# A change to a kernel

A Trainium2 kernel in raw Bass. Each change is traced through the code before it is run; then its result is given, and at the end why.

## The inputs

The reference program's inputs, by name, type and shape:

~~~text
dense_ctx: float32 [1024, 16]
ids: int32 [1024, 32]
tbl_0: float32 [125000, 64]
tbl_1: float32 [1000, 64]
tbl_2: float32 [125000, 64]
tbl_3: float32 [12500, 64]
tbl_4: float32 [125000, 64]
tbl_5: float32 [12500, 64]
tbl_6: float32 [1250, 64]
tbl_7: float32 [1000, 64]
tbl_8: float32 [12500, 64]
tbl_9: float32 [1000, 64]
tbl_10: float32 [12500, 64]
tbl_11: float32 [1000, 64]
tbl_12: float32 [12500, 64]
tbl_13: float32 [1250, 64]
tbl_14: float32 [1250, 64]
tbl_15: float32 [12500, 64]
tbl_16: float32 [12500, 64]
tbl_17: float32 [1000, 64]
tbl_18: float32 [12500, 64]
tbl_19: float32 [1250, 64]
tbl_20: float32 [1250, 64]
tbl_21: float32 [1000, 64]
tbl_22: float32 [1250, 64]
tbl_23: float32 [1250, 64]
tbl_24: float32 [1250, 64]
tbl_25: float32 [1250, 64]
tbl_26: float32 [1000, 64]
tbl_27: float32 [1000, 64]
tbl_28: float32 [1000, 64]
tbl_29: float32 [1000, 64]
tbl_30: float32 [1000, 64]
tbl_31: float32 [1000, 64]
W_top1: float32 [512, 512]
b_top1: float32 [512]
W_top2: float32 [512, 256]
b_top2: float32 [256]
W_top3: float32 [256, 1]
L0_rec_W: float32 [496, 64, 64]
~~~

## The kernel

This version passes the check below.

~~~python
import concourse.bass as bass
from concourse import mybir
from contextlib import ExitStack
FP32 = mybir.dt.float32
INT32 = mybir.dt.int32
ALU = mybir.AluOpType
ACT = mybir.ActivationFunctionType
FP32R = mybir.dt.float32r
BATCH, FIELDS, DIM, DENSE = 1024, 32, 64, 16
PAIRS = FIELDS * (FIELDS - 1) // 2
HID1, HID2 = 512, 256
PART = 128
HALF = 512
HALVES = BATCH // HALF
TILES = BATCH // PART
LEVELS = FIELDS // 2
KT = 4
O1, O2 = HID1 // PART, HID2 // PART
TURNS = [[(i, m) for m in range((i + 1) // 2, LEVELS)] for i in reversed(range(FIELDS))]
FIRST = [sum(len(t) for t in TURNS[:n]) for n in range(FIELDS + 1)]
BLOCKS = [b for t in TURNS for b in t]
NB = len(BLOCKS)
GROUP = 4
GROUPS = NB // GROUP
GROUPS_PER_KT = GROUPS // KT
CHUNK = 4
LAG = 2
AHEAD = 4
LRING, PRING, ROWRING, XRING, RAWRING = 3, 5, 5, 3, 3
def pair_row(i, j):
    return i * (2 * FIELDS - i - 1) // 2 + j - i - 1
def chunks(n):
    return (len(TURNS[n]) + CHUNK - 1) // CHUNK
CHUNKS_BEFORE = [sum(chunks(k) for k in range(n)) for n in range(FIELDS + 1)]
def prepares_after(n, k):
    return n + 1 < FIELDS and k == max(0, len(TURNS[n]) - AHEAD)
def ring_uses():
    u, of_field, of_block = 2, [0, 1], []
    for n, turn in enumerate(TURNS):
        for k in range(len(turn)):
            of_block.append(u)
            u += 1
            if prepares_after(n, k) and n + 1 > 1:
                of_field.append(u)
                u += 1
    return of_field, of_block, u
FIELD_USE, BLOCK_USE, TOP_USE = ring_uses()
USER = {**{u: ("field", n) for n, u in enumerate(FIELD_USE)}, **{u: ("block", b) for b, u in enumerate(BLOCK_USE)}}
def group_after(b):
    done = b - LAG
    return done // GROUP if done >= 0 and done % GROUP == GROUP - 1 else None
def groups_left():
    return [g for g in range(GROUPS) if GROUP * g + GROUP - 1 + LAG >= NB]
def place(b):
    g = b // GROUP
    return g // GROUPS_PER_KT, 32 * (b % GROUP) + 2 * (g % GROUPS_PER_KT)
def top1_runs(n):
    runs = {}
    for b in range(FIRST[n], FIRST[n + 1]):
        i, m = BLOCKS[b]
        part, at = place(b)
        for two in range(2):
            if 2 * m + two > i:
                runs.setdefault((part, b % GROUP, two), []).append((at + two, pair_row(i, 2 * m + two)))
    return [(part, *rows[0], len(rows)) for (part, _, _), rows in runs.items()]
def build(nc, dense_ctx, ids, tables, W_top1, b_top1, W_top2, b_top2, W_top3, W, y):
    ctx = ExitStack()
    with ctx:
        def sb(name, shape, dt=FP32):
            return ctx.enter_context(nc.sbuf_tensor(name, shape, dt))
        def sem(name):
            return ctx.enter_context(nc.semaphore(name))
        ids_sb = sb("ids_sb", [PART, TILES, FIELDS], INT32)
        dense_sb = sb("dense_sb", [PART, TILES, DENSE])
        rows = sb("rows", [PART, ROWRING, TILES, 2, DIM])
        xT = sb("xT", [PART, LEVELS, BATCH])
        xsplit = sb("xsplit", [PART, XRING, 2, BATCH], FP32R)
        wraw = sb("wraw", [PART, RAWRING, LEVELS * PART])
        wsplit = sb("wsplit", [PART, 2, LEVELS * PART], FP32R)
        prod = sb("prod", [PART, PRING, BATCH])
        w1 = sb("w1", [PART, KT, HID1])
        w1d = sb("w1d", [DENSE, HID1])
        w2 = sb("w2", [PART, O1, HID2])
        w3 = sb("w3", [PART, O2])
        b1 = sb("b1", [PART, O1])
        b2 = sb("b2", [PART, O2])
        zT = sb("zT", [PART, KT, BATCH])
        denseT = sb("denseT", [DENSE, BATCH])
        ident = sb("ident", [PART, PART])
        pick = sb("pick", [PART, 62])
        h1T, h2T = xT[:, 0:O1, :], xT[:, O1:O1 + O2, :]
        ysb = xT[0:1, O1 + O2, :]
        ring = ctx.enter_context(nc.psum_tensor("ring", [PART, LRING, HALVES, HALF], FP32))
        zacc = ctx.enter_context(nc.psum_tensor("zacc", [PART, HALVES, HALF], FP32))
        ids_in = sem("ids_in")
        dense_in = sem("dense_in")
        consts_in = sem("consts_in")
        w1_in = sem("w1_in")
        w1_zeroed = sem("w1_zeroed")
        pads_zeroed = sem("pads_zeroed")
        w_in = [sem(f"w_in{r}") for r in range(RAWRING)]
        w_high = sem("w_high")
        w_low = sem("w_low")
        rows_in = [sem(f"rows_in{r}") for r in range(ROWRING)]
        ident_zeroed = sem("ident_zeroed")
        ident_made = sem("ident_made")
        pick_zeroed = sem("pick_zeroed")
        pick_made = sem("pick_made")
        rows_twice = sem("rows_twice")
        x_transposed = sem("x_transposed")
        x_high = sem("x_high")
        x_low = sem("x_low")
        x_ready = sem("x_ready")
        dense_transposed = sem("dense_transposed")
        dense_ready = sem("dense_ready")
        left_ready = sem("left_ready")
        prod_ready = sem("prod_ready")
        groups_summed = sem("groups_summed")
        z_ready = sem("z_ready")
        h1_summed = sem("h1_summed")
        h1_ready = sem("h1_ready")
        h2_summed = sem("h2_summed")
        h2_ready = sem("h2_ready")
        y_summed = sem("y_summed")
        y_ready = sem("y_ready")
        y_out = sem("y_out")
        W1_DMAS = sum(len(top1_runs(n)) for n in range(FIELDS))
        block = ctx.enter_context(nc.Block())
        @block.sync
        def _(sp):
            sp.dma_start(ids_sb[:, :, :], ids.rearrange("(t p) f -> p t f", p=PART)).then_inc(ids_in, 16)
            for n in range(1, FIELDS):
                i = FIELDS - 1 - n
                at = DIM * (1 - i % 2)
                if n - RAWRING >= 1:
                    sp.wait_ge(w_low, CHUNKS_BEFORE[n - RAWRING + 1])
                for two in range(2):
                    sp.dma_start(
                        wraw[DIM * two:DIM * two + DIM, n % RAWRING, at:at + n * DIM].rearrange("d (p e) -> d p e", e=DIM),
                        W[pair_row(i, i + 1):pair_row(i, i + 1) + n, :, :].rearrange("p d e -> d p e"),
                    ).then_inc(w_in[n % RAWRING], 16)
                if n == 1:
                    sp.dma_start(dense_sb[:, :, :], dense_ctx.rearrange("(t p) k -> p t k", p=PART)).then_inc(dense_in, 16)
                    sp.wait_ge(w1_zeroed, 1)
                for part, partition, row, count in top1_runs(n):
                    sp.dma_start(w1[partition:partition + 2 * (count - 1) + 1:2, part, :],
                                 W_top1[row:row + 2 * GROUP * (count - 1) + 1:2 * GROUP, :]).then_inc(w1_in, 16)
            sp.dma_start(w1d[:, :], W_top1[PAIRS:PAIRS + DENSE, :]).then_inc(consts_in, 16)
            sp.dma_start(w2[:, :, :], W_top2.rearrange("(k p) n -> p k n", p=PART)).then_inc(consts_in, 16)
            sp.dma_start(w3[:, :], W_top3.rearrange("(k p) n -> p (k n)", p=PART),
                         allow_slow_non_contiguous=True).then_inc(consts_in, 16)
            sp.dma_start(b1[:, :], b_top1.rearrange("(k p) -> p k", p=PART),
                         allow_slow_non_contiguous=True).then_inc(consts_in, 16)
            sp.dma_start(b2[:, :], b_top2.rearrange("(k p) -> p k", p=PART),
                         allow_slow_non_contiguous=True).then_inc(consts_in, 16)
            sp.wait_ge(y_ready, 1)
            sp.dma_start(y.rearrange("b n -> n b"), ysb).then_inc(y_out, 16)
            sp.wait_ge(y_out, 16)
        @block.gpsimd
        def _(pool):
            nc.gpsimd.memset(ident[:, :], 0.0).then_inc(ident_zeroed, 1)
            pool.wait_ge(ident_zeroed, 1)
            nc.gpsimd.affine_select(out=ident[:, :], in_=ident[:, :], compare_op=ALU.not_equal, fill=1.0,
                                    base=0, pattern=[[-1, PART]], channel_multiplier=1).then_inc(ident_made, 1)
            pool.wait_ge(ids_in, 16)
            for n in range(FIELDS):
                f = FIELDS - 1 - n
                if n >= ROWRING:
                    pool.wait_ge(x_transposed, n - ROWRING + 1)
                for t in range(TILES):
                    nc.gpsimd.indirect_dma_start(
                        rows[:, n % ROWRING, t, 0, :], None, tables[f][:, :],
                        bass.IndirectOffsetOnAxis(ap=ids_sb[:, t, f:f + 1], axis=0),
                    ).then_inc(rows_in[n % ROWRING], 16)
        @block.tensor
        def _(pe):
            def wait_ring(u):
                if u < LRING:
                    return
                kind, k = USER[u - LRING]
                if kind == "block":
                    pe.wait_ge(prod_ready, k + 1)
                else:
                    pe.wait_ge(x_low, k + 1)
                    pe.wait_ge(x_ready, k + 1)
            def transpose_field(n):
                u = FIELD_USE[n]
                pe.wait_ge(rows_twice, n + 1)
                wait_ring(u)
                for t in range(TILES):
                    at = PART * (t % (TILES // HALVES))
                    last = nc.tensor.transpose(ring[:, u % LRING, t // (TILES // HALVES), at:at + PART],
                                               rows[:, n % ROWRING, t, :, :].rearrange("p a d -> p (a d)"), ident[:, :])
                last.then_inc(x_transposed, 1)
            def sum_group(g):
                part, k = g // GROUPS_PER_KT, g % GROUPS_PER_KT
                pe.wait_ge(prod_ready, GROUP * g + GROUP)
                if k == 0 and part > 0:
                    pe.wait_ge(z_ready, part)
                for h in range(HALVES):
                    for q in range(GROUP):
                        last = nc.tensor.matmul(zacc[32 * q:32 * q + 32, h, :], pick[:, 30 - 2 * k:62 - 2 * k],
                                                prod[:, (GROUP * g + q) % PRING, HALF * h:HALF * h + HALF],
                                                start=(k == 0), stop=(k == GROUPS_PER_KT - 1), skip_group_check=True)
                last.then_inc(groups_summed, 1)
            pe.wait_ge(ident_made, 1)
            pe.wait_ge(dense_in, 16)
            for t in range(TILES):
                at = PART * (t % (TILES // HALVES))
                last = nc.tensor.transpose(zacc[0:DENSE, t // (TILES // HALVES), at:at + PART], dense_sb[:, t, :], ident[:, :])
            last.then_inc(dense_transposed, 1)
            transpose_field(0)
            transpose_field(1)
            pe.wait_ge(dense_ready, 1)
            pe.wait_ge(pads_zeroed, 1)
            pe.wait_ge(pick_made, 2)
            for n, turn in enumerate(TURNS):
                if turn:
                    pe.wait_ge(x_low, n + 1)
                for k in range(len(turn)):
                    b = FIRST[n] + k
                    u = BLOCK_USE[b]
                    if k % CHUNK == 0:
                        pe.wait_ge(w_low, CHUNKS_BEFORE[n] + k // CHUNK + 1)
                    wait_ring(u)
                    for part in range(2):
                        for h in range(HALVES):
                            last = nc.tensor.matmul(ring[:, u % LRING, h, :], wsplit[:, n % 2, PART * k:PART * k + PART],
                                                    xsplit[:, n % XRING, 1 - part, HALF * h:HALF * h + HALF],
                                                    start=(part == 0), stop=(part == 1))
                    last.then_inc(left_ready, 1)
                    if prepares_after(n, k) and n + 1 > 1:
                        transpose_field(n + 1)
                    g = group_after(b)
                    if g is not None:
                        sum_group(g)
            for g in groups_left():
                sum_group(g)
            pe.wait_ge(prod_ready, NB)
            pe.wait_ge(w1_in, 16 * W1_DMAS)
            pe.wait_ge(consts_in, 16 * 5)
            for o in range(O1):
                cols = slice(PART * o, PART * o + PART)
                if o >= LRING:
                    pe.wait_ge(h1_ready, o - LRING + 1)
                for h in range(HALVES):
                    at = slice(HALF * h, HALF * h + HALF)
                    nc.tensor.matmul(ring[:, o % LRING, h, :], w1d[:, cols], denseT[:, at], start=True, stop=False)
                    for k in range(KT):
                        if o == 0 and h == 0:
                            pe.wait_ge(z_ready, k + 1)
                        last = nc.tensor.matmul(ring[:, o % LRING, h, :], w1[:, k, cols], zT[:, k, at],
                                                start=False, stop=(k == KT - 1))
                last.then_inc(h1_summed, 1)
            for o in range(O2):
                for h in range(HALVES):
                    for k in range(O1):
                        if o == 0 and h == 0:
                            pe.wait_ge(h1_ready, max(k, 1) + 1)
                        last = nc.tensor.matmul(ring[:, (O1 + o) % LRING, h, :], w2[:, k, PART * o:PART * o + PART],
                                                h1T[:, k, HALF * h:HALF * h + HALF], start=(k == 0), stop=(k == O1 - 1))
                last.then_inc(h2_summed, 1)
            for k in range(O2):
                pe.wait_ge(h2_ready, k + 1)
                for h in range(HALVES):
                    last = nc.tensor.matmul(ring[0:1, (O1 + O2) % LRING, h, :], w3[:, k:k + 1],
                                            h2T[:, k, HALF * h:HALF * h + HALF], start=(k == 0), stop=(k == O2 - 1))
            last.then_inc(y_summed, 1)
        @block.vector
        def _(dve):
            nc.vector.memset(pick[:, :], 0.0).then_inc(pick_zeroed, 1)
            nc.vector.memset(wsplit[:, 1, 0:DIM].bitcast(FP32), 0.0).then_inc(pads_zeroed, 1)
            nc.vector.memset(w1[:, :, :], 0.0).then_inc(w1_zeroed, 1)
            dve.wait_ge(pick_zeroed, 1)
            nc.vector.memset(pick[0:DIM, 30:31], 1.0).then_inc(pick_made, 1)
            nc.vector.memset(pick[DIM:PART, 31:32], 1.0).then_inc(pick_made, 1)
            def weights_low(n, c):
                dve.wait_ge(w_high, n)
                i = FIELDS - 1 - n
                first = DIM * (1 - i % 2) if c == 0 else PART * CHUNK * c
                cols = slice(first, PART * min(len(TURNS[n]), CHUNK * (c + 1)))
                nc.vector.tensor_tensor(wsplit[DIM:PART, n % 2, cols], wraw[DIM:PART, n % RAWRING, cols],
                                        wsplit[DIM:PART, n % 2, cols].bitcast(FP32), ALU.subtract).then_inc(w_low, 1)
            def field_low(n):
                dve.wait_ge(x_high, n + 1)
                dve.wait_ge(x_ready, n + 1)
                u = FIELD_USE[n]
                nc.vector.tensor_tensor(xsplit[:, n % XRING, 1, :], ring[:, u % LRING, :, :].rearrange("p h c -> p (h c)"),
                                        xsplit[:, n % XRING, 0, :].bitcast(FP32), ALU.subtract).then_inc(x_low, 1)
            weights_low(1, 0)
            field_low(0)
            field_low(1)
            for n, turn in enumerate(TURNS):
                for k, (i, m) in enumerate(turn):
                    b = FIRST[n] + k
                    u = BLOCK_USE[b]
                    dve.wait_ge(left_ready, b + 1)
                    if k == 0:
                        dve.wait_ge(x_ready, n + 1)
                    if b >= PRING:
                        dve.wait_ge(groups_summed, (b - PRING) // GROUP + 1)
                    nc.vector.tensor_tensor(prod[:, b % PRING, :], ring[:, u % LRING, :, :].rearrange("p h c -> p (h c)"),
                                            xT[:, m, :], ALU.mult).then_inc(prod_ready, 1)
                    if n + 1 < FIELDS:
                        for c in range(chunks(n + 1)):
                            if k == min(CHUNK * c, len(turn) - 1):
                                weights_low(n + 1, c)
                    if n + 1 < FIELDS and n + 1 > 1 and k == min(max(0, len(turn) - AHEAD) + 1, len(turn) - 1):
                        field_low(n + 1)
        @block.scalar
        def _(act):
            def copy_rows(n):
                act.wait_ge(rows_in[n % ROWRING], 16 * TILES * (n // ROWRING + 1))
                nc.scalar.copy(rows[:, n % ROWRING, :, 1, :], rows[:, n % ROWRING, :, 0, :]).then_inc(rows_twice, 1)
            def copy_field(n):
                u = FIELD_USE[n]
                act.wait_ge(x_transposed, n + 1)
                if n >= XRING:
                    act.wait_ge(left_ready, FIRST[n - XRING + 1])
                flat = ring[:, u % LRING, :, :].rearrange("p h c -> p (h c)")
                nc.scalar.copy(xsplit[:, n % XRING, 0, :], flat).then_inc(x_high, 1)
                f = FIELDS - 1 - n
                half = slice(DIM * (f % 2), DIM * (f % 2) + DIM)
                nc.scalar.copy(xT[half, f // 2, :], flat[half, :]).then_inc(x_ready, 1)
            def weights_high(n):
                i = FIELDS - 1 - n
                act.wait_ge(w_in[n % RAWRING], 32 * ((n - 1) // RAWRING + 1 if n % RAWRING else n // RAWRING))
                if n > 2:
                    act.wait_ge(left_ready, FIRST[n - 1])
                cols = slice(DIM * (1 - i % 2), PART * len(TURNS[n]))
                nc.scalar.copy(wsplit[:, n % 2, cols], wraw[:, n % RAWRING, cols]).then_inc(w_high, 1)
            def copy_part(g):
                part = g // GROUPS_PER_KT
                act.wait_ge(groups_summed, g + 1)
                nc.scalar.copy(zT[:, part, :], zacc[:, :, :].rearrange("p h c -> p (h c)")).then_inc(z_ready, 1)
            weights_high(1)
            act.wait_ge(dense_transposed, 1)
            nc.scalar.copy(denseT[:, :], zacc[0:DENSE, :, :].rearrange("p h c -> p (h c)")).then_inc(dense_ready, 1)
            copy_rows(0)
            copy_field(0)
            copy_rows(1)
            copy_field(1)
            for n, turn in enumerate(TURNS):
                if turn and n + 1 < FIELDS:
                    weights_high(n + 1)
                    copy_rows(n + 1)
                for k in range(len(turn)):
                    if prepares_after(n, k) and n + 1 > 1:
                        copy_field(n + 1)
                    g = group_after(FIRST[n] + k)
                    if g is not None and g % GROUPS_PER_KT == GROUPS_PER_KT - 1:
                        copy_part(g)
            copy_part(GROUPS - 1)
            act.wait_ge(consts_in, 16 * 5)
            for o in range(O1):
                act.wait_ge(h1_summed, o + 1)
                nc.scalar.activation(h1T[:, o, :], ring[:, o % LRING, :, :].rearrange("p h c -> p (h c)"), ACT.Relu,
                                     bias=b1[:, o:o + 1]).then_inc(h1_ready, 1)
            for o in range(O2):
                act.wait_ge(h2_summed, o + 1)
                nc.scalar.activation(h2T[:, o, :], ring[:, (O1 + o) % LRING, :, :].rearrange("p h c -> p (h c)"), ACT.Relu,
                                     bias=b2[:, o:o + 1]).then_inc(h2_ready, 1)
            act.wait_ge(y_summed, 1)
            nc.scalar.copy(ysb, ring[0:1, (O1 + O2) % LRING, :, :].rearrange("p h c -> p (h c)")).then_inc(y_ready, 1)
TABLES = [f"tbl_{f}" for f in range(FIELDS)]
INPUTS = ["dense_ctx", "ids", *TABLES, "W_top1", "b_top1", "W_top2", "b_top2", "W_top3", "L0_rec_W"]
def kernel(**inputs):
    import numpy as np
    import concourse.bacc as bacc
    from concourse.bass_utils import run_bass_kernel_spmd
    nc = bacc.Bacc("TRN2", target_bir_lowering=False, num_devices=1)
    arrays, aps = {}, {}
    for name in INPUTS:
        a = np.ascontiguousarray(inputs[name])
        arrays[f"in_{name}"] = a
        aps[name] = nc.dram_tensor(f"in_{name}", a.shape, mybir.dt.from_np(a.dtype), kind="ExternalInput").ap()
    y = nc.dram_tensor("out_y", (BATCH, 1), FP32, kind="ExternalOutput").ap()
    build(nc, aps["dense_ctx"], aps["ids"], [aps[t] for t in TABLES], aps["W_top1"], aps["b_top1"],
          aps["W_top2"], aps["b_top2"], aps["W_top3"], aps["L0_rec_W"], y)
    r = run_bass_kernel_spmd(nc, [arrays], core_ids=[0])
    return r.results[0]["out_y"]
~~~

## The check

Each version is built for the chip and then run in the instruction-level simulator with its race detector on. The run must end, and the outputs must be finite and agree with the reference within bounds. A version can fail by a data race, a semaphore race, a deadlock, NaN or inf, wrong values, a read of memory that it has not written, or a refusal by the build. The simulator fills memory that was never written with NaN and refuses most reads of bytes that still belong to an earlier tile. The race detector takes semaphore waits and drains, with what follows from them, as order. Queue order serves between TensorE's matmuls and transposes, except in the row-tile case below; on another engine it does not order a compute instruction's write after an earlier compute instruction's read, whatever the distance. It also counts as data races, when nothing orders them, two engines on one PSUM bank and 32-partition quadrant, reads included; two matmuls from different row tiles of one tiling mode into one bank and quadrant; and two Pool instructions in which different Q7 cores both read or both write the same 16 partitions, the cores being counted from each operand's start partition. A wait on an engine's compute instruction covers its earlier compute instructions. Most reads of SBUF or PSUM bytes last written under another tensor's name are refused, padding included.

## Change 1, to the kernel above

~~~diff
--- before.py
+++ after.py
@@ -24,31 +24,37 @@
 GROUPS = NB // GROUP
 GROUPS_PER_KT = GROUPS // KT
 CHUNK = 4
-LAG = 2
+LAG = 3
+POOL_FROM = 24
 AHEAD = 4
-LRING, PRING, ROWRING, XRING, RAWRING = 3, 5, 5, 3, 3
+LRING, PRING, ROWRING, XRING, RAWRING = 3, 8, 4, 3, 2
 def pair_row(i, j):
     return i * (2 * FIELDS - i - 1) // 2 + j - i - 1
 def chunks(n):
     return (len(TURNS[n]) + CHUNK - 1) // CHUNK
+def weights_chunk(n, c, size=CHUNK):
+    first = DIM * (n % 2) if c == 0 else PART * size * c
+    return slice(first, PART * min(len(TURNS[n]), size * (c + 1)))
 CHUNKS_BEFORE = [sum(chunks(k) for k in range(n)) for n in range(FIELDS + 1)]
-def prepares_after(n, k):
-    return n + 1 < FIELDS and k == max(0, len(TURNS[n]) - AHEAD)
+def group_after(b):
+    done = b - LAG
+    return done // GROUP if done >= 0 and done % GROUP == GROUP - 1 else None
+def prepared_after(n):
+    late = max(0, len(TURNS[n]) - AHEAD)
+    return max([k for k in range(late + 1) if group_after(FIRST[n] + k) is not None][-1:] or [late])
+PREPARED_AFTER = [None] + [prepared_after(n) for n in range(1, FIELDS - 1)] + [None]
 def ring_uses():
     u, of_field, of_block = 2, [0, 1], []
     for n, turn in enumerate(TURNS):
         for k in range(len(turn)):
             of_block.append(u)
             u += 1
-            if prepares_after(n, k) and n + 1 > 1:
+            if k == PREPARED_AFTER[n]:
                 of_field.append(u)
                 u += 1
     return of_field, of_block, u
 FIELD_USE, BLOCK_USE, TOP_USE = ring_uses()
 USER = {**{u: ("field", n) for n, u in enumerate(FIELD_USE)}, **{u: ("block", b) for b, u in enumerate(BLOCK_USE)}}
-def group_after(b):
-    done = b - LAG
-    return done // GROUP if done >= 0 and done % GROUP == GROUP - 1 else None
 def groups_left():
     return [g for g in range(GROUPS) if GROUP * g + GROUP - 1 + LAG >= NB]
 def place(b):
@@ -101,6 +107,7 @@
         w_in = [sem(f"w_in{r}") for r in range(RAWRING)]
         w_high = sem("w_high")
         w_low = sem("w_low")
+        w_low_pool = sem("w_low_pool")
         rows_in = [sem(f"rows_in{r}") for r in range(ROWRING)]
         ident_zeroed = sem("ident_zeroed")
         ident_made = sem("ident_made")
@@ -132,8 +139,11 @@
             for n in range(1, FIELDS):
                 i = FIELDS - 1 - n
                 at = DIM * (1 - i % 2)
-                if n - RAWRING >= 1:
-                    sp.wait_ge(w_low, CHUNKS_BEFORE[n - RAWRING + 1])
+                old = n - RAWRING
+                if old >= POOL_FROM:
+                    sp.wait_ge(w_low_pool, old - POOL_FROM + 1)
+                elif old >= 1:
+                    sp.wait_ge(w_low, CHUNKS_BEFORE[old + 1])
                 for two in range(2):
                     sp.dma_start(
                         wraw[DIM * two:DIM * two + DIM, n % RAWRING, at:at + n * DIM].rearrange("d (p e) -> d p e", e=DIM),
@@ -163,8 +173,19 @@
             nc.gpsimd.affine_select(out=ident[:, :], in_=ident[:, :], compare_op=ALU.not_equal, fill=1.0,
                                     base=0, pattern=[[-1, PART]], channel_multiplier=1).then_inc(ident_made, 1)
             pool.wait_ge(ids_in, 16)
+            def weights_low(n):
+                pool.wait_ge(w_high, n)
+                cols = weights_chunk(n, 0, LEVELS)
+                nc.gpsimd.tensor_tensor(wsplit[DIM:PART, n % 2, cols], wraw[DIM:PART, n % RAWRING, cols],
+                                        wsplit[DIM:PART, n % 2, cols].bitcast(FP32), ALU.subtract).then_inc(w_low_pool, 1)
+            def gathered(n):
+                pool.wait_ge(rows_in[n % ROWRING], 16 * TILES * (n // ROWRING + 1))
             for n in range(FIELDS):
                 f = FIELDS - 1 - n
+                if n - ROWRING >= POOL_FROM:
+                    gathered(n - 1)
+                    weights_low(n - ROWRING)
+                    pool.wait_ge(w_low_pool, n - ROWRING - POOL_FROM + 1)
                 if n >= ROWRING:
                     pool.wait_ge(x_transposed, n - ROWRING + 1)
                 for t in range(TILES):
@@ -172,6 +193,9 @@
                         rows[:, n % ROWRING, t, 0, :], None, tables[f][:, :],
                         bass.IndirectOffsetOnAxis(ap=ids_sb[:, t, f:f + 1], axis=0),
                     ).then_inc(rows_in[n % ROWRING], 16)
+            gathered(FIELDS - 1)
+            for n in range(FIELDS - ROWRING, FIELDS):
+                weights_low(n)
         @block.tensor
         def _(pe):
             def wait_ring(u):
@@ -220,7 +244,9 @@
                 for k in range(len(turn)):
                     b = FIRST[n] + k
                     u = BLOCK_USE[b]
-                    if k % CHUNK == 0:
+                    if n >= POOL_FROM and k == 0:
+                        pe.wait_ge(w_low_pool, n - POOL_FROM + 1)
+                    if n < POOL_FROM and k % CHUNK == 0:
                         pe.wait_ge(w_low, CHUNKS_BEFORE[n] + k // CHUNK + 1)
                     wait_ring(u)
                     for part in range(2):
@@ -229,7 +255,7 @@
                                                     xsplit[:, n % XRING, 1 - part, HALF * h:HALF * h + HALF],
                                                     start=(part == 0), stop=(part == 1))
                     last.then_inc(left_ready, 1)
-                    if prepares_after(n, k) and n + 1 > 1:
+                    if k == PREPARED_AFTER[n]:
                         transpose_field(n + 1)
                     g = group_after(b)
                     if g is not None:
@@ -276,9 +302,7 @@
             nc.vector.memset(pick[DIM:PART, 31:32], 1.0).then_inc(pick_made, 1)
             def weights_low(n, c):
                 dve.wait_ge(w_high, n)
-                i = FIELDS - 1 - n
-                first = DIM * (1 - i % 2) if c == 0 else PART * CHUNK * c
-                cols = slice(first, PART * min(len(TURNS[n]), CHUNK * (c + 1)))
+                cols = weights_chunk(n, c)
                 nc.vector.tensor_tensor(wsplit[DIM:PART, n % 2, cols], wraw[DIM:PART, n % RAWRING, cols],
                                         wsplit[DIM:PART, n % 2, cols].bitcast(FP32), ALU.subtract).then_inc(w_low, 1)
             def field_low(n):
@@ -301,11 +325,11 @@
                         dve.wait_ge(groups_summed, (b - PRING) // GROUP + 1)
                     nc.vector.tensor_tensor(prod[:, b % PRING, :], ring[:, u % LRING, :, :].rearrange("p h c -> p (h c)"),
                                             xT[:, m, :], ALU.mult).then_inc(prod_ready, 1)
-                    if n + 1 < FIELDS:
+                    if n + 1 < POOL_FROM:
                         for c in range(chunks(n + 1)):
                             if k == min(CHUNK * c, len(turn) - 1):
                                 weights_low(n + 1, c)
-                    if n + 1 < FIELDS and n + 1 > 1 and k == min(max(0, len(turn) - AHEAD) + 1, len(turn) - 1):
+                    if k == PREPARED_AFTER[n]:
                         field_low(n + 1)
         @block.scalar
         def _(act):
@@ -324,7 +348,7 @@
                 nc.scalar.copy(xT[half, f // 2, :], flat[half, :]).then_inc(x_ready, 1)
             def weights_high(n):
                 i = FIELDS - 1 - n
-                act.wait_ge(w_in[n % RAWRING], 32 * ((n - 1) // RAWRING + 1 if n % RAWRING else n // RAWRING))
+                act.wait_ge(w_in[n % RAWRING], 32 * ((n - 1) // RAWRING + 1))
                 if n > 2:
                     act.wait_ge(left_ready, FIRST[n - 1])
                 cols = slice(DIM * (1 - i % 2), PART * len(TURNS[n]))
@@ -345,7 +369,7 @@
                     weights_high(n + 1)
                     copy_rows(n + 1)
                 for k in range(len(turn)):
-                    if prepares_after(n, k) and n + 1 > 1:
+                    if k == PREPARED_AFTER[n]:
                         copy_field(n + 1)
                     g = group_after(FIRST[n] + k)
                     if g is not None and g % GROUPS_PER_KT == GROUPS_PER_KT - 1:
~~~

### Trace

1. Hunks in order.
- Constants: LAG 3, POOL_FROM 24, PRING 8, ROWRING 4, RAWRING 2. `weights_chunk` and `PREPARED_AFTER` are new, and `ring_uses` uses the latter. This alters the shapes of `prod`, `rows` and `wraw`.
- New semaphore `w_low_pool`.
- SP: the `wraw` reuse wait moves to `w_low_pool` for old >= 24.
- Pool: new `weights_low` (writes `wsplit`, reads `wraw`) and `gathered`, in the gather loop and in a tail.
- PE: waits on `w_low_pool` for n >= 24, and the transpose position changes.
- DVE: `weights_chunk`; `weights_low` only for n+1 < 24; `field_low` at `PREPARED_AFTER`.
- ACT: new `w_in` count; `copy_field` position.

2. Space per partition. `prod` grows 3×4 KiB, `rows` loses 4 KiB, `wraw` loses 8 KiB. The net change is zero.

3. Turn lengths. With i = 31-n, len = 16 - (32-n)//2: n=0 gives 0, n=1 gives 1, n=2 gives 1, n=3 gives 2, n=4 gives 2, n=31 gives 16. So len = ceil(n/2), and FIRST[1..6] = 0, 1, 2, 4, 6, 9. `DIM * (n % 2)` against `DIM * (1 - i % 2)`: n odd makes i even, and both give 64. The columns are unchanged.

4. `w_in` count, `32 * ((n - 1) // RAWRING + 1)`. Slot 1 takes n=1,3,5: n=1 gives 32, n=3 gives 64. Slot 0 takes n=2,4: n=2 gives 32, n=4 gives 64, n=30 gives 480 for 15 loads. The values are right. Can a later load add to the semaphore before the wait has passed? Load n+2 waits for the low part of n, which waits `w_high >= n`, which follows this wait. Closed.

5. `wraw` reuse. For old ≤ 23, `w_low >= CHUNKS_BEFORE[old + 1]` counts all DVE chunks through turn old, and DVE still issues turns 1..23. For n=26, old=24 and the wait is `w_low_pool >= 1`, the first Pool subtraction. For n=31 it is 6, turn 29. Both readers of the slot are covered, ACT's through `w_high`.

6. Does the two-slot `wraw` close a cycle? Load n+1 needs all low chunks of n-1, which DVE issues during turn n-2. ACT's `weights_high(n+1)` stands at the start of its turn n, after `copy_field(n)` of turn n-1. The last chunk c of turn n-1 is issued at k = min(4c, len-1) of turn n-2, earlier on DVE than anything in turn n. No cycle. At the start, load 3 needs `w_low >= CHUNKS_BEFORE[2]` = 1, issued up front.

7. The Pool order for late turns. At gather n=28: `gathered(27)`, `weights_low(24)` waiting `w_high >= 24`, then `x_transposed >= 25`, then the gather of 28. `w_high` 24 comes at ACT's start of turn 23, needs load 24 (DVE chunks of 22) and `left_ready >= FIRST[23]`. These need only rows up to field 23, gathered earlier. `x_transposed >= 25` is field 24's transpose, inside PE's turn 23. At n=29, `weights_low(25)` needs `w_high` 25, hence load 25 (DVE chunks of 23) and turn 23's blocks. ACT's `copy_rows(25)` has its rows already. At n=31, `weights_low(27)` comes first; ACT first needs field 28's rows after `weights_high(28)`. In the tail, `weights_low(28)` needs load 28, which needs `w_low_pool >= 3` (turn 26), already done. Rows 31 were gathered after `x_transposed >= 28`, in turn 26. All arrows point backward.

8. `gathered` counts. `gathered(27)`: slot 3, 16·8·7 = 896, the seventh use. The next gather into slot 3 is 31, issued later by Pool itself. Each wait names the full total so far, as ACT's does.

9. Pool's write to `wsplit[64:128, n % 2]`. It follows ACT's copy through `w_high >= n`, and that copy followed `left_ready >= FIRST[n - 1]`, so the readers of turn n-2 are done. PE reads after `w_low_pool >= n-23`. ACT's overwrite at n+2 follows `left_ready >= FIRST[n + 1]`, so it follows PE's wait. For odd n, columns 0:64 of slot 1 keep the `pads_zeroed` zeros. All operands are SBUF and start at partition 64. The output is float32r; the Trainium skill does not say whether a Pool `tensor_tensor` may write it, and this stays open.

10. Neighbours on Pool. The check counts two Pool instructions in which different cores both read or both write the same 16 partitions, counted from each operand's start partition. The subtraction starts at 64, so core 0 takes partitions 64-79, whereas a gather's operands start at 0. In the loop, `gathered(n - 1)` comes before it and `pool.wait_ge(w_low_pool, ...)` after it. Are gathers n-2 and older covered? Gathers 27..30 are each waited in turn. Before `weights_low(24)`, gathers up to 24 are covered: `w_high` 24 follows `copy_rows(23)`, so that covers up to 23, a correction. Gathers 24, 25 and 26 sit on other semaphores and are not waited directly. The check states that a wait on an engine's compute instruction covers its earlier compute instructions, while the Trainium skill, in "DMA: Bandwidth & Descriptors", says nothing orders DMA completions across engines. The Pool part of those gathers, reading `ids_sb`, precedes gather 27's. The DMA writes go to `rows`, which the subtraction does not touch. This is a residual risk, not a shown fault. In the tail, consecutive subtractions share start partition 64, so the same cores serve the same partitions, on alternate slots; turn n+2 is ordered through `w_high`.

11. Ring order with `PREPARED_AFTER`. The value lies in 0..late, inside the turn. PE puts block k at use u and the transpose at u+1. DVE does prod b and then `field_low(n + 1)`, which waits on `x_high` and `x_ready`, so it follows ACT's bank reads. `wait_ring` for the transpose needs use u-2, an earlier block or field. ACT's `copy_field(n + 1)` needs `left_ready >= FIRST[n - 1]`, done. Ahead of it stand `weights_high(n + 1)` and `copy_rows(n + 1)`, independent of turn n. The `xsplit` slot (n+1)%3 last served turn n-2. Closed for both halves through `x_high`.

12. `xT` write. Field n+1 writes one half of level f//2, which products of turn n may read when m equals that level. With i = 31-n and f = i-1, turn n reads m ≥ (i+1)//2. For i odd, f//2 = (i-1)/2 is below that; for i even, f//2 = i/2 - 1 is too. An earlier copy therefore overlaps nothing.

13. `prod` with PRING 8, LAG 3. Prod b waits `groups_summed >= (b-8)//4 + 1`; b=8 needs group 0, summed after block 6. Group g is issued after block 4g+6 and needs `prod_ready >= 4g+4`. Slot b%8 was read by group (b-8)//4, matching the wait. `groups_left` holds g=63 only (255+3 ≥ 256; g=62 gives 254). `copy_part(15)` stands at b=66 on ACT, and PE needs `z_ready` 1 at b=70. A `copy_field` at the same k precedes it, matching PE's transpose-then-sum order. The top layers start after `prod_ready >= NB`, with the last field use long before.

14. Forecast. No wait cycle, miscount or unordered access to the same bytes was found. The riskiest new access is the Pool subtraction into `wsplit` among the gathers, closed by `pool.wait_ge(w_high, n)`, `gathered(n - 1)` and the `w_low_pool` wait. What remains is the float32r output on Pool and the core rule against gathers 24-26. A pass is expected.

Verdict before the run: it passes the check (chance of passing: 66 in 100).

### Result

The version passed the check.

## Why change 1 passed

A near version failed with a data race:

~~~text
RaceCondition: Serialization hazard (Pool instruction with Q7 core 4 reading SBUF partitions 64-79 then Pool instruction with Q7 core 0 reading SBUF partitions 64-79): the earlier instruction completes at semaphore $111 >= 768 and engine Pool has only waited for $111 >= 640 when the current instruction issues; two Q7 cores both reading, or both writing, the same 16 SBUF partitions at the same time can corrupt data and hang the Pool engine (seen on trn2 hardware). Make the Pool engine wait for the earlier instruction's completion before it issues the current one.
Earlier instruction:
[cut]
~~~

From that version to this one:

~~~diff
--- before.py
+++ after.py
@@ -26,5 +26,5 @@
 CHUNK = 4
 LAG = 3
-POOL_FROM = 18
+POOL_FROM = 24
 AHEAD = 4
 LRING, PRING, ROWRING, XRING, RAWRING = 3, 8, 4, 3, 2
@@ -179,8 +179,12 @@
                 nc.gpsimd.tensor_tensor(wsplit[DIM:PART, n % 2, cols], wraw[DIM:PART, n % RAWRING, cols],
                                         wsplit[DIM:PART, n % 2, cols].bitcast(FP32), ALU.subtract).then_inc(w_low_pool, 1)
+            def gathered(n):
+                pool.wait_ge(rows_in[n % ROWRING], 16 * TILES * (n // ROWRING + 1))
             for n in range(FIELDS):
                 f = FIELDS - 1 - n
                 if n - ROWRING >= POOL_FROM:
+                    gathered(n - 1)
                     weights_low(n - ROWRING)
+                    pool.wait_ge(w_low_pool, n - ROWRING - POOL_FROM + 1)
                 if n >= ROWRING:
                     pool.wait_ge(x_transposed, n - ROWRING + 1)
@@ -190,4 +194,5 @@
                         bass.IndirectOffsetOnAxis(ap=ids_sb[:, t, f:f + 1], axis=0),
                     ).then_inc(rows_in[n % ROWRING], 16)
+            gathered(FIELDS - 1)
             for n in range(FIELDS - ROWRING, FIELDS):
                 weights_low(n)
~~~

The weakest place is the new Pool `weights_low` among the gathers. Its `tensor_tensor` operands start at partition 64 (`wsplit[DIM:PART, ...]`, `wraw[DIM:PART, ...]`), so Q7 core 0 reads partitions 64-79. The gather's index operand `ids_sb[:, t, f:f + 1]` starts at 0, so core 4 reads those partitions. The deciding rule comes from the check and the message: two Pool instructions in which different cores both read or both write the same 16 partitions need a completion wait or an explicit drain between them, or what follows from these, even on different tensors.

`gathered(n - 1)` supplies that wait before each subtraction in the loop. `pool.wait_ge(w_low_pool, n - ROWRING - POOL_FROM + 1)` supplies it before the next gather, and `gathered(FIELDS - 1)` before the tail.

The near version lacked all three. Its message shows core 4 and then core 0 reading 64-79, with Pool at 640 where 768 was needed. A field adds 16·8 = 128, so these are the fifth and sixth uses of one `rows_in` slot. With `POOL_FROM = 18` the first subtraction stands at n=22. The pair is likely a gather of a field among 20, 21 (a sixth use) and `weights_low(18)`. The hazard is real on trn2. The passing version was simulated; a chip run is not run.

The trace in hindsight. Step 10 decided it: the start-64 subtraction set against start-0 gathers, closed by `gathered(n - 1)` and the `w_low_pool` wait.

Step 10 first says "gathers up to 24 are covered". Through `w_high` alone that is false, and the step corrects it to 23 in the same sentence: `weights_high(24)` follows `copy_rows(23)` and precedes `copy_rows(24)`. The other steps hold.

The result settles two doubts for the build and simulator: the float32r output on Pool is accepted, and gathers 24-26, not waited on directly, raise no race. Neither is settled for the chip.

To carry over. When a Pool compute instruction whose operands start at a partition other than 0 is placed among Pool gathers whose operands start at 0, check for a completion wait on both sides: on the gathers before it, and on it before the next gather.
